# A change to a kernel

A Trainium2 kernel in raw Bass. Each change is traced through the code before it is run; then its result is given, and at the end why.

## The inputs

From the reference program:

~~~python
kernel_name = 'mk_sandwich_d2_jaxref_r8_7ec8b8'
~~~

The reference program's inputs, by name, type and shape:

~~~text
L0_attn_x: float32 [16, 256, 128]
L0_attn_in_proj_w: float32 [128, 512]
L0_attn_conv_w: float32 [256, 4]
L0_attn_conv_b: float32 [256]
L0_attn_x_proj_w: float32 [256, 40]
L0_attn_dt_proj_w: float32 [8, 256]
L0_attn_dt_proj_b: float32 [256]
L0_attn_A_log: float32 [256, 16]
L0_attn_D_param: float32 [256]
L0_attn_out_proj_w: float32 [256, 128]
L0_ffn_wq: float32 [128, 128]
L0_ffn_bq: float32 [128]
L0_ffn_wk: float32 [128, 128]
L0_ffn_bk: float32 [128]
L0_ffn_wv: float32 [128, 128]
L0_ffn_bv: float32 [128]
L0_ffn_wo: float32 [128, 128]
L0_ffn_bo: float32 [128]
L0_ffn_ln1_g: float32 [128]
L0_ffn_ln1_b: float32 [128]
L0_ffn_ln2_g: float32 [128]
L0_ffn_ln2_b: float32 [128]
L0_ffn_wr: float32 [128, 8]
L0_ffn_w1: float32 [8, 128, 512]
L0_ffn_b1: float32 [8, 512]
L0_ffn_w2: float32 [8, 512, 128]
L0_ffn_b2: float32 [8, 128]
L1_attn_W_qkv: float32 [128, 384]
L1_attn_b_qkv: float32 [384]
L1_attn_W_out: float32 [128, 128]
L1_attn_b_out: float32 [128]
L1_ffn_wqkv: float32 [2, 128, 1536]
L1_ffn_q_scale: float32 [2, 64]
L1_ffn_k_scale: float32 [2, 64]
L1_ffn_wo: float32 [2, 512, 128]
L1_ffn_ln_g: float32 [2, 128]
L1_ffn_ln_b: float32 [2, 128]
L1_ffn_w1: float32 [2, 128, 682]
L1_ffn_b1: float32 [2, 682]
L1_ffn_w2: float32 [2, 341, 128]
L1_ffn_b2: float32 [2, 128]
~~~

## The kernel

This version passes the check below. Parts that the changes do not touch are left out, as marked.

~~~python
from contextlib import ExitStack
import numpy as np
import concourse.bass as bass
from concourse import mybir
F32 = mybir.dt.float32
BF16 = mybir.dt.bfloat16
ALU = mybir.AluOpType
ACT = mybir.ActivationFunctionType
AX = mybir.AxisListType
P = 128
NB, T, C = 16, 256, 128
NTOK = NB * T
EPS = 1e-5
def at_least(eng, sem, value):
    if not isinstance(value, int) or value > 0:
        eng.wait_ge(sem, value)
class Steps:
    def __init__(self, eng, sem, per=0):
        self.eng, self.sem, self.per, self.n, self.base = eng, sem, per, 0, 0
# ... lines 20 to 32 left out
    def sb(self, name, shape, dt=F32):
        return self.ctx.enter_context(self.nc.sbuf_tensor(f"{self.tag}_{name}", shape, dt))
    def ps(self, name, shape=(P, 512), dt=F32):
        return self.ctx.enter_context(self.nc.psum_tensor(f"{self.tag}_ps_{name}", list(shape), dt))
    def sem(self, name):
        self.sems.append(self.ctx.enter_context(self.nc.semaphore(f"{self.tag}_{name}")))
        return self.sems[-1]
# ... lines 40 to 49 left out
def layout_mamba(a):
    xp = a["L0_attn_x_proj_w"].reshape(2, P, 40).transpose(1, 0, 2)
    bc = xp[:, :, 8:40]
    sel = np.zeros((96, 32, P), np.float32)
    for k in range(96):
        sel[k, k % 32] = 1.0
    return {
        "ident": np.eye(P, dtype=np.float32),
        "conv_rep": rows(a["L0_attn_conv_w"]),
        "conv_b_col": columns(a["L0_attn_conv_b"]),
        "xp_w": np.ascontiguousarray(np.concatenate([bc, bc, bc, xp[:, :, 0:8]], axis=2)),
        "dt_b_col": columns(a["L0_attn_dt_proj_b"]),
        "A_col": np.ascontiguousarray(a["L0_attn_A_log"].reshape(2, P, 16).transpose(1, 0, 2)),
        "D_col": columns(a["L0_attn_D_param"]),
        "out_w": np.ascontiguousarray(a["L0_attn_out_proj_w"].reshape(2, P, C).transpose(1, 0, 2)),
        "sel": sel.astype(mybir.dt.np(BF16)),
        "sel8": np.ascontiguousarray(sel[:, 0:8, :]).astype(mybir.dt.np(BF16)),
    }
def pad_heads(v, fill=0.0):
    v = v.reshape(v.shape[:-1] + (4, 4, 8))
    out = np.zeros(v.shape[:-1] + (32,), np.float32)
    out[..., :8] = v
    out[..., 8] = fill
# ... lines 73 to 79 stand in the diff
        "bk_pad": np.ascontiguousarray(pad_heads(a["L0_ffn_bk"], fill=1.0).T),
        "bv_row": rows(a["L0_ffn_bv"]),
        "bo_row": rows(a["L0_ffn_bo"]),
        "ln1_g_col": columns(a["L0_ffn_ln1_g"]),
        "ln1_b_col": columns(a["L0_ffn_ln1_b"]),
        "ln2_g_col": columns(a["L0_ffn_ln2_g"]),
        "ln2_b_col": columns(a["L0_ffn_ln2_b"]),
    }
def layout_experts(a):
    fresh = np.ones((P, 16, NTOK // P), np.float32)
    fresh[:, :, 0] = 0.0
    return {
        "upto": np.triu(np.ones((P, P), np.float32)),
        "ones": np.ones((P, P), np.float32),
        "order": np.ascontiguousarray(np.broadcast_to(8.0 - np.arange(8, dtype=np.float32), (P, 8))),
# ... lines 95 to 97 left out
        "b1": np.ascontiguousarray(a["L0_ffn_b1"].reshape(8, 4, P).transpose(2, 0, 1)),
    }
def layout_windows(a):
    bq, wo = a["L1_attn_b_qkv"], a["L1_attn_W_out"].reshape(4, 4, 8, C)
    wide = np.zeros((4, 4, 8, 4, 4, C), np.float32)
    for t in range(4):
        wide[:, t, :, :, t, :] = wo.transpose(0, 2, 1, 3)
    off = np.full((P, 4, P), -1e30, np.float32)
# ... lines 106 to 114 left out
def rotary_tables():
    f = np.float32
    half = np.arange(0, 64, 2, dtype=f)
    inv = (f(1.0) / f(10000.0) ** (half / f(64))).astype(f)
    t = np.arange(T, dtype=f)
# ... lines 120 to 127 left out
def layout_local(a):
    i, j = np.arange(P)[:, None], np.arange(192)[None, :]
    band = np.where((j >= i) & (j <= i + 64), 0.0, -1e30).astype(np.float32)
    down = np.zeros((P, P), np.float32)
    down[np.arange(P - 1), np.arange(1, P)] = 1.0
    carry = np.zeros((P, P), np.float32)
    carry[P - 1, 0] = 1.0
    out = {
        "identb": np.eye(P, dtype=np.float32).astype(mybir.dt.np(BF16)),
# ... lines 137 to 142 left out
    for n in range(2):
        qs, ks = a["L1_ffn_q_scale"][n], a["L1_ffn_k_scale"][n]
        row = np.stack([v for s in (qs, ks) for v in (s, np.concatenate([s[32:], s[:32]]))])
        w1 = np.zeros((P, 2, 384), np.float32)
        w1[:, :, :hid] = a["L1_ffn_w1"][n].reshape(P, 2, hid)
        b1 = np.zeros((2, 384), np.float32)
        b1[:, :hid] = a["L1_ffn_b1"][n].reshape(2, hid)
        w2 = np.zeros((384, C), np.float32)
        w2[:hid] = a["L1_ffn_w2"][n]
        out |= {
# ... lines 153 to 157 left out
            f"b1p_{n}": np.ascontiguousarray(b1.reshape(6, P).T),
# ... lines 159 to 163 left out
def phase_mamba(nc, w, x_dram, x1_dram):
    NG, GT, NCH, SQ = 8, 512, 4, 2
    NS, H, KC = 16, 2, 4
# ... lines 167 to 169 left out
    with ExitStack() as ctx:
# ... lines 171 to 213 left out
        on = m.sb("on", [P, NCH, C])
# ... lines 215 to 220 left out
        w_in = m.sem("w_in")
# ... lines 222 to 234 left out
        with nc.Block() as block:
            @block.sync
            def _(sp):
                for dst, src in ((ident[:, :], w["ident"]), (in_w[:, :], w["L0_attn_in_proj_w"]),
# ... lines 239 to 244 left out
                    sp.dma_start(dst, src).then_inc(w_in, 16)
# ... lines 246 to 260 left out
            def _(pool):
# ... lines 262 to 268 left out
                def step(g, p, s):
# ... lines 270 to 274 left out
                    b2 = bsb[s % 4][:, :].unsqueeze(1).to_broadcast([P, H, GT])
                    nc.gpsimd.tensor_tensor(bu[s % 4][:, :, :], dtu[p][:, :, :], b2, ALU.mult).then_inc(bu_rd, 1)
# ... lines 277 to 291 left out
            def _(pe):
# ... lines 293 to 358 left out
                def body(g, p, first=False, last=False):
                    for s in range(NS):
                        if s + B_AHEAD + 1 < NS:
                            b_row(g, p, s + B_AHEAD + 1)
                        elif not last:
# ... lines 364 to 403 left out
            def _(act):
                act.wait_ge(w_in, 16 * NW)
                nc.scalar.activation(a_neg[:, :, :], a_neg[:, :, :], ACT.Exp).then_inc(a_exp, 1)
                own = Steps(act, act_step, per=3)
# ... lines 408 to 429 left out
                def softplus(g, p):
                    own.turn(g)
                    for h in range(H):
                        act.wait_ge(dt_mm, 2 * g + h + 1)
                        own.mark(nc.scalar.activation(e_abs[:, h, :], pr[h][:, :], ACT.Abs, bias=dt_b[:, h:h + 1]))
                    own.settle()
                    own.mark(nc.scalar.activation(e_abs[:, :, :], e_abs[:, :, :], ACT.Exp, scale=-1.0))
                    own.settle()
# ... lines 438 to 451 left out
                def body(g, p, first=False, last=False):
                    for s in range(NS):
                        if s + B_AHEAD < NS:
                            b_copy(g, p, s + B_AHEAD)
                        elif not last:
                            b_copy(g + 1, 1 - p, s + B_AHEAD - NS)
                        for h in range(H):
                            if s + AHEAD < NS:
                                decay(g, p, s + AHEAD, h)
                            elif not last:
# ... lines 462 to 489 left out
            def _(dve):
# ... lines 491 to 496 left out
                dve.wait_ge(w_in, 16 * NW)
# ... lines 498 to 552 left out
                def times_c(g, p, s):
# ... lines 554 to 557 left out
                    c2 = c_ps[:, :].unsqueeze(1).to_broadcast([P, H, GT])
# ... lines 559 to 626 left out
def phase_attention(nc, w, x1_dram, xa_dram, h2T_dram, logit_dram):
    NH, HD, G, J, HP = 16, 8, 4, 4, 32
    NCH = T // P
    PIECES, LEAD = 4, 4
    with ExitStack() as ctx:
        m = Arena(nc, ctx, "a")
        ident = m.sb("ident", [P, P])
        wq, wk = m.sb("wq", [P, G, P]), m.sb("wk", [P, G, P])
        bq, bk = m.sb("bq", [P, G]), m.sb("bk", [P, G])
        wv, wo = m.sb("wv", [P, C]), m.sb("wo", [P, C])
        bv, bo = m.sb("bv", [P, C]), m.sb("bo", [P, C])
        wr = m.sb("wr", [P, 8])
        g1, b1, g2, b2 = (m.sb(n, [P, 1]) for n in ("g1", "b1", "g2", "b2"))
        mhalf = m.sb("mhalf", [P, NCH])
        xn = m.sb("xn", [P, NB * NCH, C])
        stat, mv = m.sb("stat", [P, NCH, 6]), m.sb("mv", [P, NCH, 2])
        ve, rstd = m.sb("ve", [P, NCH]), m.sb("rstd", [P, NCH])
        ve2, rstd2 = m.sb("ve2", [P, NCH]), m.sb("rstd2", [P, NCH])
# ... lines 645 to 652 stand in the diff
        oT = m.sb("oT", [P, G, T])
        rsum = m.sb("rsum", [P, NCH, NH])
        o = m.sb("o", [P, NCH, NH, HD])
        oT2 = m.sb("oT2", [P, T])
        ob = m.sb("ob", [P, NCH, C])
        xa = [m.sb(f"xa{i}", [P, NCH, C]) for i in range(2)]
        stat2, mv2 = m.sb("stat2", [P, NCH, 6]), m.sb("mv2", [P, NCH, 2])
        ve3, rstd3 = m.sb("ve3", [P, NCH]), m.sb("rstd3", [P, NCH])
        h2n = m.sb("h2n", [P, NCH, C])
        h2T = [m.sb(f"h2T{i}", [P, T]) for i in range(2)]
        logit = m.sb("logit", [P, NB * NCH, 8])
        s1 = m.ps("s1", (P, J, T))
        s2 = m.ps("s2", (P, J, T))
        o_ps = m.ps("o_ps", (P, G, T))
        ms = m.ps("ms", (P, G, T))
        half = [ms[:, 2 * i:2 * i + 2, :] for i in range(2)]
        flat = [h.rearrange("p a t -> p (a t)") for h in half]
        w_in, scaled, w_ready = m.sem("w_in"), m.sem("scaled"), m.sem("w_ready")
        x_in = [m.sem(f"x_in{i}") for i in range(PIECES)]
        ln_step, out_step = m.sem("ln_step"), m.sem("out_step")
# ... lines 673 to 678 stand in the diff
        var3_rd, rstd3_rd, h2_rd, h2_mm, h2_sb = (m.sem(n) for n in ("var3_rd", "rstd3_rd", "h2_rd", "h2_mm", "h2_sb"))
        lg_mm, lg_rd = m.sem("lg_mm"), m.sem("lg_rd")
        xa_out = [m.sem(f"xa_out{i}") for i in range(2)]
        h2_out = [m.sem(f"h2_out{i}") for i in range(2)]
        lg_out = m.sem("lg_out")
        xav = xa_dram.rearrange("(b c p) n -> b p c n", c=NCH, p=P)
        with nc.Block() as block:
            @block.sync
            def _(sp):
                n = NB * NCH // PIECES
                xv = x1_dram.rearrange("(i c p) n -> i p c n", c=n, p=P)
# ... lines 690 to 696 stand in the diff
                    sp.dma_start(xn[:, i * n:(i + 1) * n, :], xv[i]).then_inc(x_in[i], 16)
                def store(b, p):
                    sp.wait_ge(xa_rd, b + 1)
                    sp.dma_start(xav[b], xa[p][:, :, :]).then_inc(xa_out[p], 16)
                    sp.wait_ge(h2_sb, b + 1)
                    sp.dma_start(h2T_dram[:, bass.ds(b * T, T)], h2T[p][:, :]).then_inc(h2_out[p], 16)
                with sp.Fori(0, NB // 2) as k:
                    store(2 * k, 0)
                    store(2 * k + 1, 1)
                sp.wait_ge(lg_rd, NB)
                sp.dma_start(logit_dram, logit[:, :, :]).then_inc(lg_out, 16)
                for p in range(2):
                    sp.wait_ge(xa_out[p], 16 * NB // 2)
# ... lines 710 to 731 left out
            def _(pe):
# ... lines 733 to 735 left out
                    at_least(pe, h2_sb, b - 2)
                    for c in range(NCH):
                        last = pe.transpose(flat[1][:, c * P:(c + 1) * P], hn[:, c, :], ident[:, :])
                    last.then_inc(hT_mm, 1)
                def queries(b):
                    pe.wait_ge(hT_sb, b + 1)
                    at_least(pe, m_sb, G * (b - 1) + 2)
                    for g in range(G):
                        last = pe.matmul(ms[:, g, :], wq[:, g, :], hT[:, :], start=True, stop=True)
                    last.then_inc(q_mm, 1)
                def keys(b):
                    pe.wait_ge(q_sb, G * (b + 1))
                    for g in range(G):
# ... lines 749 to 781 stand in the diff
                    if t == 0:
                        pe.wait_ge(v_sb, b + 1)
                        at_least(pe, oT_sb, b)
                    for j in range(J):
                        last = pe.matmul(o_ps[HP * j:HP * j + HP, g, :], v[p][:, c, J * g + j, :], pt[t % 2][:, j, :],
                                         start=(c == 0), stop=(c == NCH - 1), skip_group_check=True)
                    last.then_inc(pv_mm, 1)
                def turn_heads(b):
                    pe.wait_ge(oT_sb, b + 1)
                    for c in range(NCH):
                        for g in range(G):
                            last = pe.transpose(flat[c][:, g * P:(g + 1) * P], oT[:, g, c * P:(c + 1) * P], ident[:, :])
                    last.then_inc(oq_mm, 1)
                def turn_out(b):
# ... lines 796 to 803 left out
                        last = pe.matmul(flat[1][:, c * P:(c + 1) * P], oT2[:, c * P:(c + 1) * P], wo[:, :],
                                         start=True, stop=True)
                    last.then_inc(wo_mm, 1)
                def h2_transposed(b):
                    pe.wait_ge(h2_rd, b + 1)
                    for c in range(NCH):
                        last = pe.transpose(flat[1][:, c * P:(c + 1) * P], h2n[:, c, :], ident[:, :])
                    last.then_inc(h2_mm, 1)
                def router(b, p):
                    pe.wait_ge(h2_sb, b + 1)
                    for c in range(NCH):
                        last = pe.matmul(flat[0][:, c * 8:(c + 1) * 8], h2T[p][:, c * P:(c + 1) * P], wr[:, :],
                                         start=True, stop=True)
                    last.then_inc(lg_mm, 1)
# ... lines 818 to 832 stand in the diff
                            if last < 2:
                                queries(b + 1)
                        if t == 1 and last < 2:
                            keys(b + 1)
                        if t == 2:
                            if last < 2:
                                values(b + 1)
                                pe.wait_ge(v_sb, b + 2)
                            maxima(b, 2)
                        if t == 3 and not first:
                            pe.wait_ge(m_sb, G * b + 3)
                            turn_heads(b - 1)
                        if t == 4:
                            at_least(pe, o_rd, b)
                            maxima(b, 3)
                            if not first:
                                pe.wait_ge(m_sb, G * (b + 1))
# ... lines 850 to 852 left out
                        if t == 6:
                            if last < 2:
                                at_least(pe, o2_sb, b)
                                maxima(b + 1, 0)
                            if not first:
                                h2_transposed(b - 1)
                        if t == 7:
                            if not first:
                                if last < 2:
                                    pe.wait_ge(m_sb, G * (b + 1) + 1)
                                router(b - 1, q)
                            if last < 1:
                                ln_transposed(b + 2)
                ln_transposed(0)
                queries(0)
# ... lines 868 to 874 stand in the diff
                body(0, 0, first=True)
                body(1, 1)
                with pe.Fori(1, NB // 2 - 1) as k:
                    body(2 * k, 0)
                    body(2 * k + 1, 1)
                body(NB - 2, 0, last=1)
                body(NB - 1, 1, last=2)
                weigh(NB - 1, 1, 7)
                pe.wait_ge(lg_rd, NB - 1)
                turn_heads(NB - 1)
                turn_out(NB - 1)
                project(NB - 1)
                h2_transposed(NB - 1)
                router(NB - 1, 1)
            @block.scalar
            def _(act):
                act.wait_ge(w_ready, 1)
                def ln_affine(b):
                    act.wait_ge(hT_mm, b + 1)
                    at_least(act, v_mm, b)
                    nc.scalar.activation(hT[:, :], flat[1][:, 0:T], ACT.Identity, bias=b1[:, 0:1],
                                         scale=g1[:, 0:1]).then_inc(hT_sb, 1)
                def q_bias(b, p):
                    act.wait_ge(q_mm, b + 1)
                    at_least(act, s2_mm, 8 * (b - 1))
                    for g in range(G):
                        nc.scalar.activation(qT[p][:, g, :], ms[:, g, :], ACT.Identity, bias=bq[:, g:g + 1]).then_inc(q_sb, 1)
                def exps(b, t):
                    act.wait_ge(s2_mm, 8 * b + t + 1)
                    at_least(act, pv_mm, 8 * b + t - 1)
                    nc.scalar.activation(pt[t % 2][:, :, :], s2[:, :, :], ACT.Exp).then_inc(exp_rd, 1)
# ... lines 906 to 913 left out
                def h2_affine(b, p, stored):
# ... lines 915 to 917 left out
                    nc.scalar.activation(h2T[p][:, :], flat[1][:, 0:T], ACT.Identity, bias=b2[:, 0:1],
                                         scale=g2[:, 0:1]).then_inc(h2_sb, 1)
# ... lines 920 to 943 left out
                    turns(k)
                with act.Fori(2, NB // 2 - 1) as k:
                    turns(k)
                body(NB - 2, 0, last=1)
                body(NB - 1, 1, last=2)
                heads_out(NB - 1)
                out_copy(NB - 1)
                h2_affine(NB - 1, 1, 8 * (NB - 2))
            @block.vector
            def _(dve):
                ln = Steps(dve, ln_step, per=2 * NCH + 4)
                out = Steps(dve, out_step, per=2 * NCH + 2)
                dve.memset(mhalf[:, :], -0.5)
# ... lines 957 to 963 stand in the diff
                dve.wait_ge(scaled, 1)
                for i in range(2):
                    ins = dve.memset(v[i][:, :, :, HD:HD + 1], 1.0)
                ins.then_inc(w_ready, 1)
                dve.wait_ge(w_ready, 1)
                def stats(b):
                    ln.turn(b)
                    for c in range(NCH):
                        ln.mark(dve.bn_stats(stat[:, c, :], xn[:, bass.ds(b * NCH + c, 1), :].rearrange("p o n -> p (o n)")))
                    ln.settle(apart=True)
                    for c in range(NCH):
                        ln.mark(dve.bn_aggr(mv[:, c, :], stat[:, c, :]))
                    ln.settle()
# ... lines 977 to 980 left out
                    ln.mark(dve.tensor_tensor(ve2[:, :], ve2[:, :], mv[:, :, 1], ALU.mult))
                    ln.settle()
                    dve.tensor_scalar(ve2[:, :], ve2[:, :], EPS, None, ALU.add).then_inc(var2_rd, 1)
                    for c in range(NCH):
                        row = xn[:, bass.ds(b * NCH + c, 1), :].rearrange("p o n -> p (o n)")
                        ln.mark(dve.tensor_scalar(row, row, mv[:, c, 0:1], rstd[:, c:c + 1], ALU.subtract, ALU.mult))
                    ln.settle()
                    dve.wait_ge(rstd2_rd, b + 1)
                    at_least(dve, hT_mm, b)
                    for c in range(NCH):
                        row = xn[:, bass.ds(b * NCH + c, 1), :].rearrange("p o n -> p (o n)")
                        ins = dve.tensor_scalar(hn[:, c, :], row, rstd2[:, c:c + 1], None, ALU.mult)
                    ins.then_inc(hn_rd, 1)
# ... lines 994 to 1002 stand in the diff
                    src = flat[0][:, 0:T].rearrange("p (c h d) -> p c h d", c=NCH, h=NH)
                    for c in range(NCH):
                        ins = dve.tensor_tensor(v[p][:, c, :, 0:HD], src[:, c, :, :],
                                                bv[:, :].rearrange("p (h d) -> p h d", h=NH), ALU.add)
                    ins.then_inc(v_sb, 1)
                def row_max(b, t):
                    g, c = t // NCH, t % NCH
                    dve.wait_ge(s1_mm, 8 * b + t + 1)
                    at_least(dve, m_mm, G * (b - 1) + g + 1)
                    dst = mpad[:, c, g, :].rearrange("p (j r) -> p j r", r=HP)[:, :, HD]
                    dve.tensor_reduce(dst, s1[:, :, :], AX.X, ALU.max, negate=True).then_inc(max_rd, 1)
                def put_max(b, p, g):
                    dve.wait_ge(m_mm, G * b + g + 1)
                    dve.tensor_tensor(qT[p][:, g, :], qT[p][:, g, :], flat[0][:, 0:T], ALU.add).then_inc(m_sb, 1)
                def normalise(b):
# ... lines 1018 to 1020 left out
                    for c in range(NCH):
                        src = flat[c].rearrange("p (h r) -> p h r", r=HP)
                        out.mark(dve.reciprocal(rsum[:, c, :], src[:, :, HD]))
                    out.settle()
                    for c in range(NCH):
                        src = flat[c].rearrange("p (h r) -> p h r", r=HP)
                        ins = dve.tensor_tensor(o[:, c, :, :], src[:, :, 0:HD],
                                                rsum[:, c, :].unsqueeze(2).to_broadcast([P, NH, HD]), ALU.mult)
                    ins.then_inc(o_rd, 1)
                def residual(b, p, stored):
# ... lines 1031 to 1033 left out
                    out.mark(dve.tensor_tensor(ob[:, :, :], src, bo[:, :].unsqueeze(1).to_broadcast([P, NCH, C]), ALU.add))
# ... lines 1035 to 1056 left out
                def body(b, p, first=False, last=0):
                    q = 1 - p
                    for t in range(8):
                        if t < 8 - LEAD:
                            row_max(b, t + LEAD)
                        elif last < 2:
                            row_max(b + 1, t + LEAD - 8)
# ... lines 1064 to 1091 left out
                for t in range(LEAD):
# ... lines 1093 to 1113 left out
def phase_experts(nc, w, x1_dram, xa_dram, h2T_dram, logit_dram, x2_dram):
    NE, FD, NF, CAP = 8, 512, 4, NTOK // 4
    NG, GT, NCH = 8, 512, 4
# ... lines 1117 to 1120 left out
    with ExitStack() as ctx:
# ... lines 1122 to 1124 left out
        ones = m.sb("ones", [P, P])
# ... lines 1126 to 1129 left out
        b1 = m.sb("b1", [P, NE, NF])
        b2 = m.sb("b2", [NE, C])
# ... lines 1132 to 1157 left out
        gb_ps, ms = m.ps("gb"), m.ps("ms")
        l_in, w_in, mh = m.sem("l_in"), m.sem("w_in"), m.sem("mh")
# ... lines 1160 to 1169 left out
        with nc.Block() as block:
            @block.sync
            def _(sp):
                sp.dma_start(lg[:, :, :], logit_dram).then_inc(l_in, 16)
                for dst, name in ((ident, "ident"), (upto, "upto"), (ones, "ones"), (order, "order"),
                                  (fresh, "fresh"), (w1, "w1"), (w2, "w2"), (b1, "b1"), (b2, "L0_ffn_b2"), (sel, "sel8")):
                    sp.dma_start(dst[:], w[name]).then_inc(w_in, 16)
# ... lines 1177 to 1198 left out
            def _(pe):
                pe.wait_ge(w_in, 16 * NW)
# ... lines 1201 to 1203 left out
                pe.matmul(h_ps[1][:, :], ones[:, :], flat, start=True, stop=True).then_inc(cum_mm, 1)
# ... lines 1205 to 1237 left out
                def bias(g):
                    at_least(pe, r_rd, g - 1)
                    pe.matmul(ms[:, :], b2[:, :], gT[:, bass.ds(g * GT, GT)], start=True, stop=True).then_inc(b2_mm, 1)
                def turn_back(g, p):
                    pe.wait_ge(acc_rd, NE * (g + 1))
                    for c in range(NCH):
                        last = pe.transpose(ms[:, c * P:(c + 1) * P], acc[p][:, c * P:(c + 1) * P], ident[:, :])
                    last.then_inc(r_mm, 1)
                def body(g, p, first=False):
                    for e in range(NE):
# ... lines 1248 to 1250 left out
                        for f in range(NF):
# ... lines 1252 to 1254 left out
                            elif not first:
# ... lines 1256 to 1268 left out
            def _(act):
# ... lines 1270 to 1275 left out
                def relu(g, e, f):
# ... lines 1277 to 1280 left out
                    nc.scalar.activation(hr[e % 2][:, f, :], h_ps[f][:, :], ACT.Relu, bias=b1[:, e, f:f + 1]).then_inc(relu_a, 1)
# ... lines 1282 to 1295 left out
            def _(dve):
                own = Steps(dve, route)
                def do(ins):
                    own.mark(ins)
                    own.settle()
                def wide(a):
                    return a.unsqueeze(2).to_broadcast([P, NC, NE])
# ... lines 1303 to 1311 left out
                dve.wait_ge(w_in, 16 * NW)
                def choose(src, k):
                    do(dve.tensor_reduce(top[:, :], src[:, :, :], AX.X, ALU.max))
                    do(dve.tensor_tensor(val[:, :, :], src[:, :, :], wide(top[:, :]), ALU.is_equal))
                    do(dve.tensor_tensor(val[:, :, :], val[:, :, :], order[:, :].unsqueeze(1).to_broadcast([P, NC, NE]), ALU.mult))
# ... lines 1317 to 1331 left out
                do(dve.tensor_tensor(tot[:, 1, :, :], tot[:, 1, :, :],
                                     run[:, 0, :, NC - 1:NC].to_broadcast([P, NE, NC]), ALU.add))
# ... lines 1334 to 1341 left out
                do(dve.tensor_scalar(top[:, :], top[:, :], float(np.finfo(np.float32).eps), None, ALU.max))
# ... lines 1343 to 1347 left out
                for g in range(NG):
                    cols = slice(g * GT, (g + 1) * GT)
# ... lines 1350 to 1357 left out
                def relu3(g, e):
# ... lines 1359 to 1361 left out
                    dve.tensor_scalar(hr[e % 2][:, 3, :], h_ps[3][:, :], b1[:, e, 3:4], 0.0, ALU.add, ALU.max).then_inc(relu_v, 1)
                def combine(g, p, e):
# ... lines 1364 to 1369 left out
                    if e == 0:
                        dve.wait_ge(b2_mm, g + 1)
                        at_least(dve, r_mm, g - 1)
                        dve.tensor_tensor(acc[p][:, :], yw[:, :], ms[:, :], ALU.add).then_inc(acc_rd, 1)
# ... lines 1374 to 1378 left out
                def finish(g, p):
# ... lines 1380 to 1382 left out
                    dve.tensor_tensor(r[:, :, :], ms[:, :].rearrange("p (c n) -> p c n", c=NCH), ag[p][:, :, :], ALU.add).then_inc(r_rd, 1)
# ... lines 1384 to 1399 left out
                def body(g, p, first=False):
                    for e in range(NE):
# ... lines 1402 to 1404 left out
                        elif not first:
# ... lines 1406 to 1426 left out
def phase_windows(nc, w, x2_dram, x3_dram, r_dram):
    NT, TAIL, HD = 18, WTOK - P, 8
    NG, SQ, NCH = NB // 2, 2, 4
# ... lines 1430 to 1432 left out
    with ExitStack() as ctx:
# ... lines 1434 to 1446 left out
        at = m.sb("at", [P, 4, 4, P])
        aT = [m.sb(f"aT{i}", [P, 4, P]) for i in range(4)]
        on, oT = m.sb("on", [P, SQ * NWIN, WIN]), m.sb("oT", [P, 4, SQ * NWIN, HD])
# ... lines 1450 to 1459 left out
        w_in, x_in, w_rd, own_s, ln_s = m.sem("w_in"), [m.sem(f"x_in{i}") for i in range(3)], m.sem("w_rd"), m.sem("own_s"), m.sem("ln_s")
# ... lines 1461 to 1472 left out
        with nc.Block() as block:
            @block.sync
            def _(sp):
# ... lines 1476 to 1479 left out
                sp.dma_start(ident[:], w["ident"]).then_inc(w_in, 16)
                for k in (1, 2):
                    for b in tiles_of(k):
                        sp.dma_start(xt[:, b, :], x_seq[b, 0:P, :]).then_inc(x_in[k], 16)
                    if k == 1:
                        for dst, name in ((wqkv, "L1_attn_W_qkv"), (bqk, "bqk_row"), (bv, "bv_col"), (identb, "identb"),
                                          (off, "off_heads"), (wx, "wout_wide"), (bo, "bout_row")):
                            sp.dma_start(dst[:], w[name]).then_inc(w_in, 16)
# ... lines 1488 to 1515 left out
            def _(pe):
# ... lines 1517 to 1524 left out
                def values(n):
                    b0, b1 = 3 * n, min(3 * n + 3, NB)
                    bank = (o_ps, y_ps)[n % 2]
                    pe.wait_ge(xT_sb, min(6, 2 * ((b1 - 1 - 4) // 6 + 2)) if b1 > 4 else 2)
                    at_least(pe, v_sb, n - 1)
                    pe.matmul(bank[:, 0:(b1 - b0) * WTOK], wqkv[:, 2 * C:3 * C], xT[:, b0:b1, :].rearrange("p b t -> p (b t)"),
# ... lines 1531 to 1538 left out
                def scores(g):
                    if g == 0:
                        pe.wait_ge(qk_sb, NB)
                    at_least(pe, ex_rd, 16 * g)
                    for i in range(4):
                        pe.matmul(s_ps[i][:, :], identb[:, :], off[:, :], start=True, stop=False, skip_group_check=True)
                    for j in range(4):
                        b, tl = SQ * g + j // 2, j % 2
                        for i in range(4):
                            rows_ = slice(WIN * i, WIN * (i + 1))
                            last = pe.matmul(s_ps[i][:, j * P:(j + 1) * P], qk[rows_, b, tl, 0:C], qk[rows_, b, tl, C:2 * C],
                                             start=False, stop=True, skip_group_check=True)
                    last.then_inc(s_mm, 1)
# ... lines 1552 to 1558 left out
                def weigh(g, i):
                    n = 4 * g + i
                    pe.wait_ge(aT_sb, n + 1)
                    if i == 0:
                        at_least(pe, on_rd, g)
                        if g == 0:
                            pe.wait_ge(v_sb, 6)
                    for j in range(4):
                        win = 2 * i + j % 2
                        k = NWIN * (j // 2) + win
                        last = pe.matmul(o_ps[:, k * WIN:(k + 1) * WIN], aT[i][:, j, :],
                                         vT[:, SQ * g + j // 2, HOP * win:HOP * win + WIN], start=True, stop=True)
                    last.then_inc(pv_mm, 1)
# ... lines 1572 to 1592 left out
                scores(0)
                for g in range(NG):
                    for i in range(4):
                        turn_a(g, i)
                        if i > 0:
                            weigh(g, i - 1)
                    if g + 1 < NG:
                        scores(g + 1)
                    weigh(g, 3)
# ... lines 1602 to 1605 left out
            def _(act):
# ... lines 1607 to 1615 left out
                def copy_v(n):
                    b0, b1 = 3 * n, min(3 * n + 3, NB)
                    act.wait_ge(v_mm, n + 1)
                    nc.scalar.activation(vT[:, b0:b1, :].rearrange("p b t -> p (b t)"), (o_ps, y_ps)[n % 2][:, 0:(b1 - b0) * WTOK],
# ... lines 1620 to 1650 left out
            def _(dve):
                own = Steps(dve, own_s)
                ln = Steps(dve, ln_s)
                dve.memset(mhalf[:, :], -0.5)
                dve.wait_ge(w_in, 16 * NW)
                scale = float(HD) ** -0.5
                own.mark(dve.tensor_scalar(wqkv[:, 0:C], wqkv[:, 0:C], scale, None, ALU.mult))
                own.mark(dve.tensor_scalar(bqk[:, 0:C], bqk[:, 0:C], scale, None, ALU.mult))
                own.settle()
# ... lines 1660 to 1674 left out
                def bias(b):
                    dve.wait_ge(qk_mm, b + 1)
                    dve.tensor_tensor(qk[:, b, :, :], s_ps[b % 4][:, :].rearrange("p (i n) -> p i n", i=2),
                                      bqk[:, :].unsqueeze(1).to_broadcast([P, 2, 2 * C]), ALU.add).then_inc(qk_sb, 1)
                def maxima(g, i):
                    dve.wait_ge(s_mm, g + 1)
                    at_least(dve, ex_rd, 16 * g)
                    dve.tensor_reduce(nb[:, :, 2 * i:2 * i + 2], s_ps[i][:, :].rearrange("p (s l k) -> p s l k", s=2, l=2),
                                      AX.X, ALU.max, negate=True).then_inc(nb_rd, 1)
                def divide(g):
# ... lines 1685 to 1690 left out
                    dve.tensor_tensor(on[:, :, :], o_ps[:, :].rearrange("p (k t) -> p k t", t=WIN),
                                      ri[:, :, :].rearrange("p s k -> p (s k)").unsqueeze(2).to_broadcast([P, SQ * NWIN, WIN]),
# ... lines 1693 to 1708 left out
                def take(g):
                    dve.wait_ge(y_mm, g + 1)
                    at_least(dve, yn_rd, g)
                    dve.tensor_tensor(y[:, :, :], y_ps[:, :].rearrange("p (c n) -> p c n", c=NCH),
                                      bo[:, :].unsqueeze(1).to_broadcast([P, NCH, C]), ALU.add).then_inc(y_rd, 1)
# ... lines 1714 to 1733 left out
                for g in range(NG + 2):
                    if g < NG:
                        for i in range(4):
                            maxima(g, i)
# ... lines 1738 to 1748 left out
def phase_local_attention(nc, w, layer, r_dram, out_dram):
    NH, HD, NP, NCH = 8, 64, 4, 2
# ... lines 1751 to 1755 left out
    with ExitStack() as ctx:
# ... lines 1757 to 1771 left out
        qT = [m.sb(f"qT{i}", [P, NP, T]) for i in range(2)]
        kT = [m.sb(f"kT{i}", [P, 2, NP, T]) for i in range(2)]
# ... lines 1774 to 1786 left out
        w_in, w_rd, top_s = m.sem("w_in"), m.sem("w_rd"), m.sem("top_s")
# ... lines 1788 to 1795 left out
        with nc.Block() as block:
            @block.sync
            def _(sp):
                for b in range(4):
                    sp.dma_start(rt[b][:, :, :], rv[b]).then_inc(r_in[b], 16)
                    if b == 0:
                        for dst, src in ((ident, w["ident"]), (identb, w["identb"]), (mask, w["band"]),
                                         (wqkv, wv_("wqkv")), (wo, wv_("wo")), (tab, w["rotary"]),
                                         (scale_row, wv_("qk_scale"))):
                            sp.dma_start(dst[:], src).then_inc(w_in, 16)
# ... lines 1806 to 1818 left out
            def _(pool):
                pool.wait_ge(w_rd, 1)
                def rotate(b, c):
# ... lines 1822 to 1830 left out
                    nc.gpsimd.tensor_tensor(kn[:, :, :], c3[:, 1, :, :], rinv[:, NH:].unsqueeze(2).to_broadcast([P, NH, HD]),
# ... lines 1832 to 1839 left out
            def _(pe):
# ... lines 1841 to 1868 left out
                def scores(b, p, u):
                    c, j = u // NP, u % NP
                    n = U * b + u
                    if j == 0:
                        pe.wait_ge(qkT_sb, 3 * (NCH * b + c + 1))
                    at_least(pe, ex_rd, 2 * (n - 1))
                    k0 = 0 if c == 0 else P - HD
                    nk = P if c == 0 else 192
                    for h in range(2):
                        dst = s_ps[u % 2][:, h * 192:h * 192 + nk]
                        pe.matmul(dst, identb[:, :], mask[:, 192 - nk:], start=True, stop=False)
                        last = pe.matmul(dst, qT[p][:, j, c * P:(c + 1) * P], kT[p][:, h, j, k0:k0 + nk], start=False, stop=True)
                    last.then_inc(s_mm, 1)
# ... lines 1882 to 1892 left out
                def weigh(b, p, u):
                    c, j = u // NP, u % NP
                    n = U * b + u
                    pe.wait_ge(pT_sb, n + 1)
                    if j == 0:
                        at_least(pe, oT_sb, NCH * b + c)
                        if c == 0:
                            pe.wait_ge(v_sb, NCH * (b + 1))
                    for h in range(2):
                        dst = o_ps[h * HD:(h + 1) * HD, j * P:(j + 1) * P]
                        cols = slice((2 * j + h) * HD, (2 * j + h + 1) * HD)
                        last = pe.matmul(dst, v[p][:, c, cols], pT[u % 2][:, h, :], start=True, stop=(c == 0), skip_group_check=True)
                        if c == 1:
                            last = pe.matmul(dst, v[p][:, 0, cols], pT[u % 2][:, 2 + h, :], start=False, stop=True, skip_group_check=True)
                    last.then_inc(pv_mm, 1)
# ... lines 1908 to 1913 left out
                def lagged(b, p, u, lag, first, do):
                    if u >= lag:
                        do(b, p, u - lag)
                    elif not first:
                        do(b - 1, 1 - p, u - lag + U)
                def body(b, p, i, first=False, last=0):
                    for u in range(U):
                        scores(b, p, u)
                        lagged(b, p, u, 2, first, transpose_p)
                        lagged(b, p, u, 3, first, weigh)
# ... lines 1924 to 1943 left out
                        if u == 7:
                            if last == 0:
                                pe.wait_ge(hT_sb, 2 * (b + 3))
                            elif last == 1:
# ... lines 1948 to 1969 left out
                weigh(NB - 1, 1, U - 3)
                transpose_p(NB - 1, 1, U - 1)
                weigh(NB - 1, 1, U - 2)
                weigh(NB - 1, 1, U - 1)
# ... lines 1974 to 1976 left out
            def _(act):
# ... lines 1978 to 1994 left out
                def qk_copy(b, p, c):
# ... lines 1996 to 1999 left out
                    cols = slice(c * P, (c + 1) * P)
                    for h in range(2):
                        rows_ = slice(h * HD, (h + 1) * HD)
                        nc.scalar.copy(kT[p][rows_, h, :, cols],
                                       qk_ps[rows_, 1, :].rearrange("p (j t) -> p j t", j=NP)).then_inc(qkT_sb, 1)
                    nc.scalar.copy(qT[p][:, :, cols], qk_ps[:, 0, :].rearrange("p (j t) -> p j t", j=NP)).then_inc(qkT_sb, 1)
# ... lines 2006 to 2028 left out
                def body(b, p, first=False, last=0):
                    q = 1 - p
                    for u in range(U):
                        if u >= 2:
                            p_copy(b, u - 2)
                        elif not first:
# ... lines 2035 to 2071 left out
            def _(dve):
                own = Steps(dve, pn_s, per=0)
                dve.memset(mhalf[:, :], -0.5)
                dve.memset(hT[:, 0:1], 0.0)
                for i in range(2):
                    dve.memset(kT[i][:, :, :, :], 0.0)
                    dve.memset(pn[i][:, :, 0:HD], 0.0)
                dve.wait_ge(w_in, 16 * NW)
# ... lines 2080 to 2083 left out
                def rotary(b, c):
# ... lines 2085 to 2088 left out
                    def table(i, d0, d1):
                        return tab[:, c, :, i, d0:d1].unsqueeze(2).to_broadcast([P, 2, NH, d1 - d0])
# ... lines 2091 to 2107 left out
                def maxima(b, p, u):
                    c, j = u // NP, u % NP
                    n = U * b + u
                    dve.wait_ge(s_mm, n + 1)
                    nk = P if c == 0 else 192
                    if u == 0:
                        dve.wait_ge(qs_rd, NCH * (b + 1))
                    src = s_ps[u % 2][:, 0:384].rearrange("p (h k) -> p h k", h=2)[:, :, 0:nk]
                    at_least(dve, nb_rd, n)
                    dve.tensor_reduce(top[:, :], src, AX.X, ALU.max, negate=True).then_inc(top_s, 1)
                    dve.wait_ge(top_s, n + 1)
                    at_least(dve, ex_rd, 2 * (n - 1))
                    dve.tensor_tensor(nbias[:, u % 2, :], top[:, :], qs[p][:, c, 2 * j:2 * j + 2], ALU.mult).then_inc(nb_rd, 1)
# ... lines 2121 to 2125 left out
                    at_least(dve, pn_rd, n)
                    dve.reciprocal(ri[:, :], rs[:, u % 2, :]).then_inc(pn_s, 1)
                    dve.wait_ge(pn_s, n + 1)
                    at_least(dve, pT_mm, n - 1)
                    for h in range(2):
                        ins = dve.tensor_scalar(pn[u % 2][:, h, 256 - nk:256], pe_[u % 2][:, h, 0:nk], ri[:, h:h + 1], None, ALU.mult)
                    ins.then_inc(pn_rd, 1)
                def residual(b, p, i, c):
                    n = NCH * b + c
                    dve.wait_ge(wo_mm, n + 1)
                    if c == 0:
                        at_least(dve, r_out[p], 8 * (b - p))
                    dve.tensor_tensor(ro[p][:, c, :], a_ps[:, 0:C], rt[i][:, c, :], ALU.add).then_inc(ro_rd, 1)
# ... lines 2139 to 2149 stand in the diff
                            residual(b - 1, q, (i - 1) % 4, 1)
                        if u in (0, 4) and last < 2:
                            rotary(b + 1, u // 4)
                        if u in (1, 5) and last < 2:
                            square_sums(b + 1, u // 4)
                        if u in (3, 7) and last < 2:
                            q_scale(b + 1, q, u // 4)
                for c in range(NCH):
                    rotary(0, c)
                    square_sums(0, c)
                    q_scale(0, 0, c)
                body(0, 0, 0, first=True)
                body(1, 1, 1)
# ... lines 2163 to 2175 left out
def phase_local_ffn(nc, w, layer, r_dram, out_dram, x_dram=None):
    NG, NCH, GT, NF = 8, 4, 512, 3
# ... lines 2178 to 2182 left out
    with ExitStack() as ctx:
# ... lines 2184 to 2186 left out
        b1, b2 = m.sb("b1", [P, 2 * NF]), m.sb("b2", [P, C])
# ... lines 2188 to 2201 left out
        on = m.sb("on", [P, NCH, C])
# ... lines 2203 to 2205 left out
        w_in, w_rd = m.sem("w_in"), m.sem("w_rd")
# ... lines 2207 to 2212 left out
        with nc.Block() as block:
            @block.sync
            def _(sp):
# ... lines 2216 to 2221 left out
                for dst, src in ((ident, w["ident"]), (down, w["down"]), (carry, w["carry"]), (w1, wv_("w1p")),
                                 (w2, wv_("w2p")), (b1, wv_("b1p")), (b2, wv_("b2_row")), (lg, wv_("ln_g_col")),
                                 (lb, wv_("ln_b_col"))):
                    sp.dma_start(dst[:], src).then_inc(w_in, 16)
# ... lines 2226 to 2251 left out
            def _(pe):
                pe.wait_ge(w_in, 16 * (NW - 1))
# ... lines 2254 to 2305 left out
            def _(act):
# ... lines 2307 to 2316 left out
                def gelu(g, p, f):
                    act.wait_ge(h_mm, 2 * NF * g + 2 * f + 1)
                    at_least(act, hid_rd, NF * (g - 2) + f + 1)
                    nc.scalar.activation(gl[p][:, f, :], h_ps[(p + f) % 2][:, :], ACT.Gelu, bias=b1[:, NF + f:NF + f + 1]).then_inc(gl_rd, 1)
# ... lines 2321 to 2338 left out
            def _(dve):
# ... lines 2340 to 2342 left out
                dve.wait_ge(w_in, 16 * (NW - 1))
# ... lines 2344 to 2359 left out
                def gated(g, p, f):
# ... lines 2361 to 2363 left out
                    dve.scalar_tensor_tensor(hid[p][:, f, :], h_ps[2 + (p + f) % 2][:, :], b1[:, f:f + 1], gl[p][:, f, :],
                                             ALU.add, ALU.mult).then_inc(hid_rd, 1)
                def finish(g, p):
                    end.turn(g)
                    dve.wait_ge(o_mm, g + 1)
                    dve.tensor_tensor(ob[:, :, :], o_ps[:, :].rearrange("p (c n) -> p c n", c=NCH),
                                      b2[:, :].unsqueeze(1).to_broadcast([P, NCH, C]), ALU.add).then_inc(ob_rd, 1)
# ... lines 2371 to 2427 left out
def kernel(**inputs):
# ... lines 2429 to 2436 left out
    w = {name: nc.dram_tensor(f"in_{name}", a.shape, mybir.dt.from_np(a.dtype), kind="ExternalInput").ap()
# ... lines 2438 to 2442 left out
~~~

## The check

Each version is built for the chip and then run in the instruction-level simulator with its race detector on. The run must end, and the outputs must be finite and agree with the reference within bounds. A version can fail by a data race, a semaphore race, a deadlock, NaN or inf, wrong values, a read of memory that it has not written, or a refusal by the build. The simulator fills memory that was never written with NaN and refuses most reads of bytes that still belong to an earlier tile. The race detector takes semaphore waits and drains, with what follows from them, as order. Queue order serves between TensorE's matmuls and transposes, except in the row-tile case below; on another engine it does not order a compute instruction's write after an earlier compute instruction's read, whatever the distance. It also counts as data races, when nothing orders them, two engines on one PSUM bank and 32-partition quadrant, reads included; two matmuls from different row tiles of one tiling mode into one bank and quadrant; and two Pool instructions in which different Q7 cores both read or both write the same 16 partitions, the cores being counted from each operand's start partition. A wait on an engine's compute instruction covers its earlier compute instructions. Most reads of SBUF or PSUM bytes last written under another tensor's name are refused, padding included.

## Change 1, to the kernel above

~~~diff
--- before.py
+++ after.py
@@ -73,7 +73,6 @@
     return np.ascontiguousarray(out.reshape(v.shape[:-2] + (P,)))
 def layout_attention(a):
     return {
-        "own_rows": np.kron(np.eye(4, dtype=np.float32), np.ones((32, 1), np.float32)),
         "wq_pad": pad_heads(a["L0_ffn_wq"]),
         "wk_pad": pad_heads(a["L0_ffn_wk"]),
         "bq_pad": np.ascontiguousarray(pad_heads(a["L0_ffn_bq"]).T),
@@ -645,8 +644,7 @@
         hn = m.sb("hn", [P, NCH, C])
         hT = m.sb("hT", [P, T])
         qT = [m.sb(f"qT{i}", [P, G, T]) for i in range(2)]
-        kT = [m.sb(f"kT{i}", [P, G, J, T]) for i in range(2)]
-        own = m.sb("own", [P, J])
+        kT = [m.sb(f"kT{i}", [P, G, T]) for i in range(2)]
         v = [m.sb(f"v{i}", [P, NCH, NH, HP]) for i in range(2)]
         mpad = m.sb("mpad", [P, NCH, G, P])
         pt = [m.sb(f"pt{i}", [P, J, T]) for i in range(2)]
@@ -673,6 +671,7 @@
         var_rd, rstd_rd, var2_rd, rstd2_rd = m.sem("var_rd"), m.sem("rstd_rd"), m.sem("var2_rd"), m.sem("rstd2_rd")
         hn_rd, hT_mm, hT_sb = m.sem("hn_rd"), m.sem("hT_mm"), m.sem("hT_sb")
         q_mm, q_sb, k_mm, k_sb, v_mm, v_sb = (m.sem(n) for n in ("q_mm", "q_sb", "k_mm", "k_sb", "v_mm", "v_sb"))
+        pair_mm = m.sem("pair_mm")
         s1_mm, max_rd, m_mm, m_sb = m.sem("s1_mm"), m.sem("max_rd"), m.sem("m_mm"), m.sem("m_sb")
         s2_mm, exp_rd, pv_mm, oT_sb = m.sem("s2_mm"), m.sem("exp_rd"), m.sem("pv_mm"), m.sem("oT_sb")
         oq_mm, o_rd, o2_mm, o2_sb, wo_mm, xa_rd = (m.sem(n) for n in ("oq_mm", "o_rd", "o2_mm", "o2_sb", "wo_mm", "xa_rd"))
@@ -690,7 +689,7 @@
                 sp.dma_start(xn[:, 0:n, :], xv[0]).then_inc(x_in[0], 16)
                 loads = ((ident, "ident"), (wq, "wq_pad"), (wk, "wk_pad"), (bq, "bq_pad"), (bk, "bk_pad"),
                          (wv, "L0_ffn_wv"), (wo, "L0_ffn_wo"), (bv, "bv_row"), (bo, "bo_row"), (wr, "L0_ffn_wr"),
-                         (own, "own_rows"), (g1, "ln1_g_col"), (b1, "ln1_b_col"), (g2, "ln2_g_col"), (b2, "ln2_b_col"))
+                         (g1, "ln1_g_col"), (b1, "ln1_b_col"), (g2, "ln2_g_col"), (b2, "ln2_b_col"))
                 for dst, name in loads:
                     sp.dma_start(dst[:], w[name]).then_inc(w_in, 16)
                 for i in range(1, PIECES):
@@ -749,33 +748,54 @@
                         last = pe.matmul(ms[:, g, :], wk[:, g, :], hT[:, :], start=True, stop=True)
                     last.then_inc(k_mm, 1)
                 def values(b):
-                    pe.wait_ge(k_sb, G * (b + 1))
+                    pe.wait_ge(k_sb, b + 1)
                     for c in range(NCH):
                         last = pe.matmul(flat[0][:, c * P:(c + 1) * P], hT[:, c * P:(c + 1) * P], wv[:, :],
                                          start=True, stop=True)
                     last.then_inc(v_mm, 1)
-                def scores1(b, p, t):
+                def s1_pair(p, t, js):
                     g, c = t // NCH, t % NCH
+                    for j in js:
+                        r = slice(HP * j, HP * j + HP)
+                        last = pe.matmul(s1[:, j, :], qT[p][r, g, c * P:(c + 1) * P], kT[p][r, g, :], start=True, stop=True)
+                    return last
+                def s2_pair(p, t, js):
+                    g, c = t // NCH, t % NCH
+                    for j in js:
+                        r = slice(HP * j, HP * j + HP)
+                        last = pe.matmul(s2[:, j, :], kT[p][r, g, c * P:(c + 1) * P], qT[p][r, g, :], start=True, stop=True)
+                    return last
+                def wait_s1(b, t):
                     if t == 0:
-                        pe.wait_ge(k_sb, G * (b + 1))
+                        pe.wait_ge(k_sb, b + 1)
                     at_least(pe, max_rd, 8 * b + t)
-                    for j in range(J):
-                        last = pe.matmul(s1[:, j, :], qT[p][:, g, c * P:(c + 1) * P], kT[p][:, g, j, :], start=True, stop=True)
-                    last.then_inc(s1_mm, 1)
+                def wait_s2(b, t):
+                    if t % NCH == 0:
+                        pe.wait_ge(m_sb, G * b + t // NCH + 1)
+                    at_least(pe, exp_rd, 8 * b + t)
+                def scores(b, p, t, b1, p1, t1):
+                    wait_s2(b, t)
+                    wait_s1(b1, t1)
+                    s1_pair(p1, t1, (0, 2))
+                    s2_pair(p, t, (1, 3))
+                    s1_pair(p1, t1, (1, 3)).then_inc(s1_mm, 1)
+                    s2_pair(p, t, (0, 2)).then_inc(s2_mm, 1)
+                def first_scores(t):
+                    wait_s1(0, t)
+                    s1_pair(0, t, (0, 2)).then_inc(pair_mm, 1)
+                    pe.wait_ge(pair_mm, t + 1)
+                    s1_pair(0, t, (1, 3)).then_inc(s1_mm, 1)
+                def last_scores(b, p, t):
+                    wait_s2(b, t)
+                    s2_pair(p, t, (1, 3)).then_inc(pair_mm, 1)
+                    pe.wait_ge(pair_mm, t + 1)
+                    s2_pair(p, t, (0, 2)).then_inc(s2_mm, 1)
                 def maxima(b, g):
                     pe.wait_ge(max_rd, 8 * b + 2 * g + 2)
                     at_least(pe, m_sb, G * b + g)
                     for c in range(NCH):
                         last = pe.transpose(flat[0][:, c * P:(c + 1) * P], mpad[:, c, g, :], ident[:, :])
                     last.then_inc(m_mm, 1)
-                def scores2(b, p, t):
-                    g, c = t // NCH, t % NCH
-                    if c == 0:
-                        pe.wait_ge(m_sb, G * b + g + 1)
-                    at_least(pe, exp_rd, 8 * b + t)
-                    for j in range(J):
-                        last = pe.matmul(s2[:, j, :], kT[p][:, g, j, c * P:(c + 1) * P], qT[p][:, g, :], start=True, stop=True)
-                    last.then_inc(s2_mm, 1)
                 def weigh(b, p, t):
                     g, c = t // NCH, t % NCH
                     pe.wait_ge(exp_rd, 8 * b + t + 1)
@@ -818,15 +838,16 @@
                 def body(b, p, first=False, last=0):
                     q = 1 - p
                     for t in range(8):
-                        scores2(b, p, t)
+                        if t < 8 - LEAD:
+                            scores(b, p, t, b, p, t + LEAD)
+                        elif last < 2:
+                            scores(b, p, t, b + 1, q, t + LEAD - 8)
+                        else:
+                            last_scores(b, p, t)
                         if t > 0:
                             weigh(b, p, t - 1)
                         elif not first:
                             weigh(b - 1, q, 7)
-                        if t < 8 - LEAD:
-                            scores1(b, p, t + LEAD)
-                        elif last < 2:
-                            scores1(b + 1, q, t + LEAD - 8)
                         if t == 0:
                             at_least(pe, lg_rd, b - 1)
                             maxima(b, 1)
@@ -868,7 +889,7 @@
                 keys(0)
                 values(0)
                 for t in range(LEAD):
-                    scores1(0, 0, t)
+                    first_scores(t)
                 pe.wait_ge(v_sb, 1)
                 maxima(0, 0)
                 ln_transposed(1)
@@ -957,7 +978,7 @@
                 dve.memset(mpad[:, :, :, :], 0.0)
                 for i in range(2):
                     dve.memset(v[i][:, :, :, :], 0.0)
-                dve.wait_ge(w_in, 16 * 15)
+                dve.wait_ge(w_in, 16 * 14)
                 s = float(HD) ** -0.5
                 dve.tensor_scalar(wq[:, :, :], wq[:, :, :], s, None, ALU.mult)
                 dve.tensor_scalar(bq[:, :], bq[:, :], s, None, ALU.mult).then_inc(scaled, 1)
@@ -994,9 +1015,7 @@
                 def k_bias(b, p):
                     dve.wait_ge(k_mm, b + 1)
                     at_least(dve, s2_mm, 8 * (b - 1))
-                    for g in range(G):
-                        dve.scalar_tensor_tensor(kT[p][:, g, :, :], ms[:, g, :].unsqueeze(1).to_broadcast([P, J, T]), bk[:, g:g + 1],
-                                                 own[:, :].unsqueeze(2).to_broadcast([P, J, T]), ALU.add, ALU.mult).then_inc(k_sb, 1)
+                    dve.tensor_tensor(kT[p][:, :, :], ms[:, :, :], bk[:, :].unsqueeze(2).to_broadcast([P, G, T]), ALU.add).then_inc(k_sb, 1)
                 def v_bias(b, p):
                     dve.wait_ge(v_mm, b + 1)
                     at_least(dve, pv_mm, 8 * (b - 1))
@@ -2139,11 +2158,11 @@
                 def body(b, p, i, first=False, last=0):
                     q = 1 - p
                     for u in range(U):
+                        maxima(b, p, u)
                         if u > 0:
                             divide(b, u - 1)
                         elif not first:
                             divide(b - 1, U - 1)
-                        maxima(b, p, u)
                         if u == 0 and not first:
                             residual(b - 1, q, (i - 1) % 4, 0)
                         if u == 3 and not first:
~~~

### Trace

1. Hunks in order.
- `layout_attention`: drops the host table `own_rows`.
- `kT[i]` shrinks from `[P, G, J, T]` to `[P, G, T]`; `own` is removed.
- New semaphore `pair_mm`.
- `loads` loses `own`: 14 entries, all on `w_in`.
- PE: `values` waits `k_sb >= b + 1`; `scores1` and `scores2` become `s1_pair`, `s2_pair` (32-row operands `r = slice(HP * j, HP * j + HP)`), `wait_s1`, `wait_s2`, `scores`, `first_scores`, `last_scores`. They touch `s1`, `s2`, `qT`, `kT`, `s1_mm`, `s2_mm`, `pair_mm`.
- PE `body`: the s1 matmuls for `t + LEAD` move ahead of `weigh`, into `scores`.
- Prologue: `first_scores(t)`.
- DVE: `w_in` wait becomes `16 * 14`.
- `k_bias`: one `tensor_tensor` over all of `ms`, one `k_sb` increment per batch.
- `phase_local_attention` DVE `body`: `maxima(b, p, u)` moves ahead of `divide`.

2. `w_in`. The new tuple holds ident, wq, wk, bq, bk, wv, wo, bv, bo, wr (10) and g1, b1, g2, b2 (14). 14 × 16 = 224 matches the DVE wait. Lines 710 to 735 are left out; a second `w_in` wait there cannot be checked.

3. `k_sb`. Formerly G = 4 increments per batch, now one. `values` and `wait_s1` both wait `b + 1`: 1 for batch 0, 16 for batch 15. The two printed waits agree with the new count. The `tensor_tensor` has one PSUM input (`ms`) and one SBUF input (`bk` broadcast), both `[128, 4, 256]`; it writes every byte of `kT[p]` before `wait_s1` at `t == 0` lets PE read it.

4. Values. `pad_heads` places head j of group g on rows 32j..32j+31 (8 data rows, row 8 the fill, the rest zero weight and zero bias). The old mask `own` zeroed all rows of `kT` outside group j, so a 128-row contraction equalled a contraction over rows 32j..32j+31. The new slice `r` selects those rows. Row 8 carries `bk` fill 1.0 against the negated maximum that `put_max` adds into `qT`. The arithmetic is unchanged.

5. Tiles and banks. `s1` is `(P, 4, 256)` fp32: 1 KiB per j, so j = 0, 1 share one 2 KiB bank (call it A0) and j = 2, 3 the next (A1). `s2` likewise: B0, B1. Each matmul has K = 32 at start partition 32j. The Trainium skill, "TensorE: Matmul & The Clock Gate", states that the row tile follows the operands' start partition, at 0/32/64/96, so j names the row tile, and all four starts are allowed. M = 128, so each output covers all four quadrants of its bank. Hence j = 0 and j = 1 write one bank and quadrant from different row tiles, as do j = 2 and j = 3.

6. `first_scores(t)`. It issues j = 0 (A0, tile 0) and j = 2 (A1, tile 2), with `pair_mm` incremented on the last; `pe.wait_ge(pair_mm, t + 1)` follows; then j = 1 (A0) and j = 3 (A1). For t = 0..3 the value runs 1..4 and each wait needs its own increment. A wait on a compute instruction covers the engine's earlier compute instructions, so j = 0 is ordered before j = 1. Between calls, `at_least(pe, max_rd, t)` follows `row_max`, which waited on `s1_mm`. The prologue is closed by `pe.wait_ge(pair_mm, t + 1)`.

7. `last_scores`. It runs only for `last == 2`, t = 4..7. `pair_mm` stands at 4 after the prologue; t = 4 raises it to 5 and waits 5; t = 7 raises it to 8 and waits 8. The counts continue correctly, and no other increment can meet those waits.

8. `scores(0, 0, 0, 0, 0, 4)`, the first call in `body(0, 0, first=True)`. Waits: `m_sb >= 1`; `exp_rd` at 0 is skipped; `max_rd >= 4`. Then, with t1 = 4 (g = 2, c = 0):
- `s1_pair(p1, t1, (0, 2))`: tile 0 into A0, tile 2 into A1, no increment.
- `s2_pair(p, t, (1, 3))`: tile 1 into B0, tile 3 into B1, no increment.
- `s1_pair(p1, t1, (1, 3))`: tile 1 into A0, tile 3 into A1, then `s1_mm`.
- `s2_pair(p, t, (0, 2))`: tile 0 into B0, tile 2 into B1, then `s2_mm`.
What orders tile 0's write of A0 before tile 1's write of A0? No `wait_ge` stands between these four lines. The first pair increments nothing, so no wait could name it; `pair_mm` is not used here. The two `s2` matmuls in between are only distance on the queue. The check accepts queue order between TensorE instructions except across row tiles, and counts two matmuls from different row tiles of one tiling mode into one bank and quadrant as a race. All eight are 32-row by 128-column, one mode. The Trainium skill, "PSUM — Partial Sum Buffer", says software must synchronise different row tiles on one bank, and that disjoint columns do not help. Does the intervening tile-1 matmul into B0 give order? It precedes the tile-1 write of A0 on the same tile, but it is itself unordered with the tile-0 write. Four pairs are therefore unordered: A0 (0, 1), A1 (2, 3), B0 (1, 0), B1 (3, 2), in every `scores` call, through b = 15, t = 3.

9. Moved s1 waits. `wait_s1(b + 1, 0)` at t = 4 needs `k_sb >= b + 2`; `keys(b + 1)` was issued at t = 1 and `values(b + 1)` already waited that value at t = 2. `max_rd >= 8b + t + 4` now precedes the s2 matmuls of step t. It needs `row_max` of index 8b + t + 3, whose `s1_mm` came from the previous `scores`; DVE issues it at its step t − 1. Its `m_mm` wait refers to the previous batch. The rest of the DVE and ACT loop order is left out; the printed lines show no cycle.

10. Local attention. `maxima(n)` now precedes `divide(n − 1)`. It waits `s_mm >= n + 1`, `nb_rd >= n`, `ex_rd >= 2(n − 1)`; for n = 5: 6, 5, 8. PE's `scores(n)` needs `ex_rd >= 2(n − 1)` and earlier `transpose_p(n − 3)`, which depends on `divide(n − 3)`, already issued. `top` and `nbias` keep their own waits, `ri` keeps `pn_rd` and `pn_s`. ACT's exp waits on `rs` and `pe_` are left out. This phase also runs after `phase_attention`.

11. Weighing. Counts, values and operands close. The unordered cross-tile writes of step 8 depend on no timing: they follow from the missing wait, on the first `scores` call of batch 0, before any local-attention code. A build refusal of the 96-partition start has no support in the printed lines. The forecast is a data race on `s1` bank A0 between j = 0 and j = 1.

Verdict before the run: it fails with a data race (chance of passing: 12 in 100).

### Result

The version failed with a data race.

~~~text
PsumBankConflict: PSUM bank conflict (core 0): PE WRITE(a_ps_s1) and the earlier PE WRITE(a_ps_s1) both use PSUM bank 0, partitions 0-31, and nothing orders them: the earlier instruction is PE instruction #769 and engine PE is only synchronized with PE instructions through #766. PSUM collision: two Tensor Engine matmuls from different row tiles (stationary operands at SBUF partitions 0 and 32, tiling mode 32x128) write the same PSUM bank quadrant (partitions 0-127 and 0-127) without ordering. The PE array runs different row tiles of one tiling mode concurrently; on trn2 this is NRT error 1004 (PSUM_COLLISION) at 4 or more fp32 columns per matmul and silently wrong sums at 1-2 columns.
Prior Instruction I-4473 :  PE Matmult wait:S[a_max_rd]>=4 out=[dt.float32@a_ps_s1_set:[[1024, 128], [1, 256]]] in=[dt.float32@a_kT0_set+512:[[1024, 32], [1, 256]], dt.float32@a_qT0_set+512:[[1024, 32], [1, 128]]] start_tensor_calc=True stop_tensor_calc=True tile_size=(32, 128) tile_position=(0, 0) 
Current Instruction I-4477 :  PE Matmult out=[dt.float32@a_ps_s1_set+256:[[1024, 128], [1, 256]]] in=[dt.float32@a_kT0_set+33280:[[1024, 32], [1, 256]], dt.float32@a_qT0_set+33280:[[1024, 32], [1, 128]]] start_tensor_calc=True stop_tensor_calc=True tile_size=(32, 128) tile_position=(32, 0) 
~~~

## Trying a fix

Step 8 found it: I-4473 is tile 0's `s1` write behind `a_max_rd>=4`, I-4477 tile 1's at +256 in bank 0; PE synchronization reaches #766, not #769. Every `scores` call needs a wait between its halves, with `last_scores` counts continued.

~~~diff
--- before.py
+++ after.py
@@ -778,5 +778,6 @@
                     wait_s1(b1, t1)
                     s1_pair(p1, t1, (0, 2))
-                    s2_pair(p, t, (1, 3))
+                    s2_pair(p, t, (1, 3)).then_inc(pair_mm, 1)
+                    pe.wait_ge(pair_mm, 8 * b + t + LEAD + 1)
                     s1_pair(p1, t1, (1, 3)).then_inc(s1_mm, 1)
                     s2_pair(p, t, (0, 2)).then_inc(s2_mm, 1)
@@ -789,5 +790,5 @@
                     wait_s2(b, t)
                     s2_pair(p, t, (1, 3)).then_inc(pair_mm, 1)
-                    pe.wait_ge(pair_mm, t + 1)
+                    pe.wait_ge(pair_mm, 8 * b + t + LEAD + 1)
                     s2_pair(p, t, (0, 2)).then_inc(s2_mm, 1)
                 def maxima(b, g):
~~~

The wait covers both first pairs, so all four bank conflicts close; `max_rd` and `exp_rd` order successive calls. The prologue leaves `pair_mm` at 4, the first `scores` waits 5, the last 128, and `last_scores` waits 129 to 132. Each increment is waited for before the next. The remaining risk is a second fault in the earlier `max_rd` wait or the local-attention reorder, whose partners are partly left out; passing is likely. Chance of passing: 82 in 100.

The patched version passed the check.

The run confirms that one `pair_mm` wait per `scores` call, with the continued counts in `last_scores`, ends the conflict; the patched version was not run on a chip. It cures the fault and keeps the 32-row operands. It gives up overlap between the first four matmuls of a call and the last four, so the second half of `s1` also waits for the first half of `s2`. The run did not test the local-attention reorder alone.

## Why change 1 failed

The rule comes from the Trainium skill, "PSUM — Partial Sum Buffer": two TensorE writes from different row tiles of one tiling mode into one bank and quadrant collide if they overlap, so software has to synchronise them. Before the change, `scores1` and `scores2` used full 128-row operands, one row tile, where queue order sufficed.

On a chip (not run), overlap at 256 columns would raise error 1004.

The trace in hindsight. Step 8 decided it, on step 5's bank arithmetic.

Steps 2, 9 and 10 rested partly on left-out lines (a possible second `w_in` wait, the DVE and ACT loop order, the ACT waits), as did step 6 for the prologue's `row_max`. The patched version keeps the `w_in` count, the earlier `max_rd` wait and the local-attention order, which settles those in the simulator only. The build accepted the start at partition 96.

The three other pairs of step 8 are not named in the message; the patched version's `pair_mm` wait orders them too. Step 7's counts held for the failing version, where `scores` left `pair_mm` alone; once `scores` increments it, `last_scores` needs new ones.

To carry over. When a change slices matmul operands to 32-row starts, map each output to its PSUM bank and quadrant. Every two writes from different row tiles of one tiling mode into one bank and quadrant must be ordered by a semaphore wait or a drain, directly or through what follows from other waits; interleaving other matmuls gives no order.
